# A change to a kernel

A Trainium2 kernel in raw Bass. Each change is traced through the code before it is run; then its result is given, and at the end why.

## The inputs

From the reference program:

~~~python
kernel_name = 'mk_adaln_ffn_d1_seqx_r8_3f3190'
~~~

The reference program's inputs, by name, type and shape:

~~~text
x: float32 [8, 256, 128]
cond_8: float32 [8, 8]
L0_cond_skill_gate: float32 [8, 128, 512]
L0_cond_skill_up: float32 [8, 128, 512]
L0_cond_skill_down: float32 [8, 512, 128]
L0_cond_shared_gate: float32 [128, 512]
L0_cond_shared_up: float32 [128, 512]
L0_cond_shared_down: float32 [512, 128]
L0_ffn_shared_w1: float32 [256, 128]
L0_ffn_shared_w2: float32 [128, 256]
L0_ffn_expert_w1: float32 [8, 256, 128]
L0_ffn_expert_w2: float32 [8, 128, 256]
L0_ffn_router_w: float32 [8, 128]
L0_ffn_ln_gamma: float32 [128]
L0_ffn_ln_beta: float32 [128]
~~~

## The kernel

This version passes the check below. Parts that the changes do not touch are left out, as marked.

~~~python
from contextlib import ExitStack
import concourse.bass as bass
from concourse import mybir
P = 128
ALU = mybir.AluOpType
ACT = mybir.ActivationFunctionType
F32 = mybir.dt.float32
F16 = mybir.dt.float16
U32 = mybir.dt.uint32
AX = mybir.AxisListType.X
WS = 256.0
LN_EPS = 1e-5
MIN_SCALE = 1e-5
def span(start, size):
    return slice(start, start + size) if isinstance(start, int) else bass.ds(start, size)
def moe_adaln_ffn(nc, x, cond, g_w, u_w, d_w, sg_w, su_w, sd_w, fs1, fs2, fe1, fe2, router, gamma, beta, out):
    B, S, D = x.shape
    E, _, I = g_w.shape
    NE, F, _ = fe1.shape
    assert (B, S, D, E, I, NE, F) == (8, 256, P, 8, 512, 8, 256)
    T = B * S
    BT = 2 * S
    NB = T // BT
    NT = BT // P
    NJ = S // P
    W = 3 * I
    SH = E
    NF = NE + 1
    FC = F // P
    K2 = 2
    DOWN_LAG = 3
    SHQ = 2 * B
    NQ = SHQ + 4 * B
    NG = 2
    GB = NB // NG
    GN = GB * NT
    GT = GN + NE - 1
    GU = -(-GT // 4)
    def unit_tiles(j):
        return min(4, GT - (j % GU) * 4)
    UNITS = ([("shared", n) for n in range(GB)] + [("tiles", j) for j in range(GU)]
             + [("shared", n) for n in range(GB, NB)] + [("tiles", j) for j in range(GU, NG * GU)])
    NU = len(UNITS)
    sorted_dram = [nc.dram_tensor(f"sorted_scratch{g}", (GT * P, D), F32, kind="Internal").ap() for g in range(NG)]
    routed_dram = [nc.dram_tensor(f"routed_scratch{g}", (GT * P, D), F32, kind="Internal").ap() for g in range(NG)]
    with ExitStack() as ctx:
        def sb(name, shape, dt=F32):
            return ctx.enter_context(nc.sbuf_tensor(name, shape, dt))
        def sem(name):
            return ctx.enter_context(nc.semaphore(name))
# ... lines 51 to 61 left out
        routerT = sb("routerT", [P, NE])
# ... lines 63 to 71 left out
        SH_SLOT = 4
        SLOTS = [3] + [e // 2 + 1 if e % 2 else e // 2 - 1 for e in range(1, E)]
        region = sb("region", [P, 5 * W])
        w16 = sb("w16", [P, (E + 1) * 2 * W], F16)
        w2q = region[:, 0:NF * F]
        tern1T = region[:, NF * F:NF * F + NF * F // 2].bitcast(F16)
        at = NF * F + NF * F // 2
        hx16 = [region[:, at + r * BT:at + (r + 1) * BT].bitcast(F16).rearrange("p (h t) -> p h t", h=2)
                for r in range(2)]
        at += 2 * BT
        s_sb = [region[:, at + r * BT:at + (r + 1) * BT] for r in range(4)]
        assert at + 4 * BT <= 5 * W
        f1_raw = sb("f1_raw", [P, NF * F])
        f2_raw = sb("f2_raw", [P, NF * F])
        scales = sb("scales", [P, NF * 3])
        sums = sb("sums", [P, NF * 3])
        halves = sb("halves", [P, 2, NF * 3])
        abs_junk = sb("abs_junk", [P, 2 * F], F16)
        above1 = sb("above1", [P, F], F16)
        below1 = sb("below1", [P, F], F16)
        above2 = sb("above2", [P, F])
        below2 = sb("below2", [P, F])
        tern1 = sb("tern1", [P, NF * F], F16)
        g_sb = sb("g_sb", [P, 2, 2 * S])
        a_sb = sb("a_sb", [P, 2, 2 * S])
        a16 = sb("a16", [P, 4, 2, 2 * S], F16)
        shared = sb("shared", [P, T])
        c_sb = sb("c_sb", [P, BT])
# ... lines 100 to 106 left out
        h_all = sb("h_all", [P, T])
# ... lines 108 to 132 left out
        def bank(name):
            return ctx.enter_context(nc.psum_tensor(name, [P, 512], F32))
# ... lines 135 to 137 left out
        ps_a = bank("ps_a")
        ps_b = bank("ps_b")
# ... lines 140 to 167 left out
        ahi_done = sem("ahi_done")
        alo_pool = sem("alo_pool")
        alo_dve = sem("alo_dve")
        down_done = sem("down_done")
# ... lines 172 to 177 left out
        norm_done = sem("norm_done")
        t2_done = sem("t2_done")
        h_done = sem("h_done")
        logits_done = sem("logits_done")
        lmax_done = sem("lmax_done")
        ldif_done = sem("ldif_done")
# ... lines 184 to 188 left out
        slots_ready = sem("slots_ready")
# ... lines 190 to 193 left out
        abs_done = sem("abs_done")
        thr_done = sem("thr_done")
        tstep = sem("tstep")
        tern_done = sem("tern_done")
        wq_done = sem("wq_done")
        tern_in = [sem("tern_in_shared"), sem("tern_in_routed")]
        w2t_done = sem("w2t_done")
        w2_done = sem("w2_done")
# ... lines 202 to 218 left out
        def w_cols(e, part, col):
            return span(e * (2 * W) + (part * W + col), P)
        def raw_cols(slot, part):
            return region[:, span(slot * W + part * I, I)]
        def raw_down(slot):
            return raw_cols(slot, 2).rearrange("p (c d) -> p c d", d=D)
        def w_hi(e, col, size):
            return span(e * (2 * W) + col, size)
        def w_lo(e, col, size):
            return span(e * (2 * W) + (W + col), size)
        def spread(ap, n):
            return ap.unsqueeze(2).broadcast_to([P, ap.shape[1], n])
        def over_rows(ap, n):
            return ap.unsqueeze(1).broadcast_to([P, n, ap.shape[1]])
        def alo_of(Q):
            return (alo_pool, Q + 1) if Q < SHQ else (alo_dve, Q - SHQ + 1)
        def shared_units(u):
            return sum(kind == "shared" for kind, _ in UNITS[:u])
        def tile_units(u):
            return sum(kind == "tiles" for kind, _ in UNITS[:u])
        def unit_rows(j):
            first = j % GU * 4 * P
            return slice(first, first + unit_tiles(j) * P)
        def z_parts(u):
            kind, at = UNITS[u]
            return 2 if kind == "shared" else -(-unit_tiles(at) // 2)
        def z_before(u):
            return 2 * u
        @block.sync
        def _(sp):
            def load_x(n):
                sp.dma_start(x_tok[:, n * BT:(n + 1) * BT].rearrange("p (b r) -> p b r", b=2),
                             x[2 * n:2 * n + 2].rearrange("b (p j) d -> p b (j d)", j=NJ)).then_inc(x_in[n], 16)
            def load_expert(e):
                slot, done = SLOTS[e], expert_in[e % 2]
                if e >= 2:
                    sp.wait_ge(done, 48 * (e // 2))
                users = [at for at in range(e) if SLOTS[at] == slot]
                if slot == SH_SLOT or users:
                    sp.wait_ge(wlo_done, max(users[-1] + 2, 3) if users else 1)
                sp.dma_start(raw_cols(slot, 0), g_w[e]).then_inc(done, 16)
                sp.dma_start(raw_cols(slot, 1), u_w[e]).then_inc(done, 16)
                sp.dma_start(raw_down(slot), d_w[e].rearrange("(c p) d -> p c d", p=P)).then_inc(done, 16)
# ... lines 262 to 272 left out
            for e in range(2, E):
                load_expert(e)
                if e == 3:
                    sp.dma_start(f1_raw[:, 0:F].rearrange("p (c d) -> p c d", d=D),
                                 fs1.rearrange("(c p) d -> p c d", p=P)).then_inc(ffn_in, 16)
                    sp.dma_start(f2_raw[:, 0:F], fs2).then_inc(ffn_in, 16)
                if e == 4:
                    sp.dma_start(f1_raw[:, F:].rearrange("p (c d) -> p c d", d=D),
# ... lines 281 to 289 left out
            for f in range(NF):
                sp.wait_ge(tern_done, f + 1)
                for c in range(FC):
                    cols = slice(f * F + c * P, f * F + (c + 1) * P)
                    sp.dma_start(tern1T[:, cols], tern1[:, cols], transpose=True).then_inc(tern_in[f > 0], 16)
            for j in range(NG * GU):
                g, n = j // GU, unit_tiles(j)
# ... lines 297 to 307 left out
        def _(pe):
# ... lines 309 to 324 left out
            def down(Q, e):
                if Q < SHQ:
                    batch, first, final = Q // 2, Q % 2 == 0, Q % 2 == 1
                    if first and batch >= 2:
                        pe.wait_ge(out_taken, batch - 1)
                    if Q == 0:
                        pe.wait_ge(wlo_done, 1)
                else:
                    batch, first, final = (Q - SHQ) // 4, Q % 4 == 0, Q % 4 == 3
                    if first:
                        pe.wait_ge(out_taken, B + batch - 1)
                alo, count = alo_of(Q)
                pe.wait_ge(alo, count)
                dst = ps_out[batch % 2][:, 0:S]
                for m in range(2):
                    col = 2 * I + (2 * (Q % 2) + m) * P
                    hi, lo = (a16[:, Q % 4, part, m * S:(m + 1) * S] for part in range(2))
                    pe.matmul(dst, w16[:, w_cols(e, 0, col)], hi, start=first and m == 0, stop=False)
                    pe.matmul(dst, w16[:, w_cols(e, 0, col)], lo, start=False, stop=False)
                    last = pe.matmul(dst, w16[:, w_cols(e, 1, col)], hi, start=False, stop=final and m == 1)
                last.then_inc(down_done, 1)
            def x_transpose(n):
                pe.wait_ge(x_in[n], 16)
                if n >= 2:
                    pe.wait_ge(xlo_done, n - 1)
                for t in range(NT):
                    last = pe.transpose(x_bank[n][:, t * P:(t + 1) * P],
                                        x_tok[:, (n * NT + t) * P:(n * NT + t + 1) * P], ident[:, :])
                last.then_inc(xt_done, 1)
            def to_tokens(n):
                pe.wait_ge(out_taken, B + 2 * n + 2)
                if n >= 1:
                    pe.wait_ge(ldif_done, n)
                for t in range(NT):
                    last = pe.transpose(ps_a[:, t * P:(t + 1) * P], c_sb[:, t * P:(t + 1) * P], ident[:, :])
                last.then_inc(t1_done, 1)
            def to_features(n, bank_free, count):
                pe.wait_ge(norm_done, n + 1)
                pe.wait_ge(bank_free, count)
                for t in range(NT):
                    last = pe.transpose(ps_b[:, t * P:(t + 1) * P], norm[:, n * NT + t, :], ident[:, :])
                last.then_inc(t2_done, 1)
            def logits(n):
                pe.wait_ge(h_done, n + 1)
                for t in range(NT):
                    cols = slice((n * NT + t) * P, (n * NT + t + 1) * P)
                    last = pe.matmul(ps_a[:, t * NE:(t + 1) * NE], h_all[:, cols], routerT[:, :],
                                     start=True, stop=True)
                last.then_inc(logits_done, 1)
            def second_weights(k, bank_free, count):
                pe.wait_ge(bank_free, count)
                for f in range(2 * k, min(2 * k + 2, NF)):
                    pe.wait_ge(wq_done, f + 1)
                    for c in range(FC):
                        last = pe.transpose(ps_b[:, (f % 2) * F + c * P:(f % 2) * F + (c + 1) * P],
                                            f2_raw[:, f * F + c * P:f * F + (c + 1) * P], ident[:, :])
                last.then_inc(w2t_done, 1)
            def ranks(g, bank_):
                pe.wait_ge(chosen_done, GB * (g + 1))
                wide = (GN + 1) * NE
                picks = chosen_e[:, g, :, :].rearrange("p t e -> p (t e)")
                pe.matmul(bank_[:, 0:wide], earlier[:, :], picks, start=True, stop=False)
                for s in range(1, GN + 1):
                    last = pe.matmul(bank_[:, s * NE:wide], ones[:, :], picks[:, 0:wide - s * NE], start=False,
                                     stop=s == GN)
                last.then_inc(rank_done, 1)
            def chosen(m):
                at = (m // 2) * 8 + m % 2
                return pe.value_load(top_i[0:1, at:at + 1], min_val=0, max_val=E - 1)
# ... lines 394 to 404 left out
            pe.wait_ge(small_in, 48)
            pe.transpose(ps_b[:, 0:NE], router_sb[:, :], ident[0:NE, 0:NE]).then_inc(rt_ready, 1)
            pe.wait_ge(pick, 2 * B)
            pe.wait_ge(wlo_done, E + 1)
            experts += [chosen(0)] * 2
            for Q in range(SHQ, NQ):
                i, q = divmod(Q - SHQ, 8)
                gate_up(Q, experts[Q])
                if Q % 2 == 1 and Q < NQ - 1:
                    experts += [chosen((Q - SHQ) // 2 + 1)] * 2
                if i >= 2 and q == 0:
                    to_features(i - 2, w2_done, i - 1)
                if i >= 2 and q == 2:
                    logits(i - 2)
                if (i, q) == (1, 2):
                    second_weights(0, rt_copied, 1)
                if (i, q) == (2, 3):
                    second_weights(1, h_done, 1)
                if i >= 1 and q == 4:
                    to_tokens(i - 1)
                if (i, q) == (3, 5):
                    pe.wait_ge(h_done, 2)
                    ranks(0, ps_b)
                if (i, q) == (3, 7):
                    second_weights(2, slots_ready, 1)
                down(Q - DOWN_LAG, experts[Q - DOWN_LAG])
            def sorted_T(j):
                pe.wait_ge(hs_in[j % 2], 16 * (j // 2 + 1))
                if j >= 2:
                    pe.wait_ge(ht_taken, j - 1)
                else:
                    pe.wait_ge(out_taken, 2 * B - 1 + j)
                for t in range(unit_tiles(j)):
                    last = pe.transpose(ps_hT[j % 2][:, t * P:(t + 1) * P], hs_sb[j % 2][:, t, :], ident[:, :])
                last.then_inc(ht_done, 1)
            def expert_of(j, t):
                at = j % GU * 4 + t
                return pe.value_load(tile_e[0:1, j // GU, at:at + 1], min_val=1, max_val=NE)
            tile_experts = {}
            def first_layer(u):
                kind, at = UNITS[u]
                pe.wait_ge(hx_done, u + 1)
                if kind == "tiles":
                    pe.wait_ge(tiles_ready, at // GU + 1)
                    tile_experts[u] = [expert_of(at, t) for t in range(unit_tiles(at))]
                if kind == "shared":
                    pe.wait_ge(tern_in[0], 16 * FC)
                else:
                    pe.wait_ge(tern_in[1], 16 * FC * NE)
                for k in range(2):
                    if u == 0:
                        pe.wait_ge((gelu_done, prod_done)[k], NQ - 1)
                    else:
                        pe.wait_ge(silu_done, z_before(u) + k - 1)
                    if kind == "shared":
                        w = tern1T[:, k * P:(k + 1) * P]
                        for part in range(2):
                            last = pe.matmul(ps_z[k][:, :], w, hx16[u % 2][:, part, :], start=part == 0, stop=part == 1)
                    else:
                        for t in range(2 * k, min(2 * k + 2, unit_tiles(at))):
                            for c in range(FC):
                                w = tern1T[:, bass.ds(tile_experts[u][t] * F + c * P, P)]
                                col = (t % 2) * F + c * P
                                for part in range(2):
                                    last = pe.matmul(ps_z[k][:, col:col + P], w,
                                                     hx16[u % 2][:, part, t * P:(t + 1) * P],
                                                     start=part == 0, stop=part == 1)
                    last.then_inc(z_done, 1)
            def second_layer(u):
                kind, at = UNITS[u]
                pe.wait_ge(w2_done, 1 if u < GB else 5)
                if u < 2:
                    pe.wait_ge((gelu_done, prod_done)[u], NQ)
                elif UNITS[u - 2][0] == "shared":
                    pe.wait_ge(base_done, shared_units(u - 1))
                else:
                    pe.wait_ge(y_copied, tile_units(u - 1))
                pe.wait_ge(silu_done, z_before(u) + 2)
                for t in range(NT if kind == "shared" else unit_tiles(at)):
                    for c in range(FC):
                        if kind == "shared":
                            s = s_sb[(2 * u + c) % 4][:, t * P:(t + 1) * P]
                            w = w2q[:, c * P:(c + 1) * P]
                        else:
                            col = (t % 2) * F + c * P
                            s = s_sb[(2 * u + t // 2) % 4][:, col:col + P]
                            w = w2q[:, bass.ds(tile_experts[u][t] * F + c * P, P)]
                        last = pe.matmul(ps_y[u % 2][:, t * P:(t + 1) * P], s, w, start=c == 0, stop=c == FC - 1)
                last.then_inc(y_done, 1)
            first_layer(0)
            down(NQ - 3, experts[NQ - 3])
            down(NQ - 2, experts[NQ - 2])
            to_features(2, w2_done, 3)
            first_layer(1)
            down(NQ - 1, experts[NQ - 1])
            second_layer(0)
            logits(2)
            second_weights(3, h_done, 3)
            sorted_T(0)
            second_layer(1)
            to_tokens(3)
            second_weights(4, w2_done, 4)
            sorted_T(1)
            first_layer(2)
            sorted_T(2)
            to_features(3, w2_done, 5)
            first_layer(3)
            second_layer(2)
            logits(3)
            sorted_T(3)
            first_layer(4)
            second_layer(3)
            pe.wait_ge(ldif_done, 4)
            ranks(1, ps_a)
            first_layer(5)
            second_layer(4)
            first_layer(6)
            second_layer(5)
            first_layer(7)
            second_layer(6)
            sorted_T(4)
            second_layer(7)
# ... lines 527 to 538 left out
        def _(act):
# ... lines 540 to 544 left out
            def shared_hi(part):
                act.wait_ge(shared_in[part], 16)
                act.activation(w16[:, w_hi(SH, part * I, I)], raw_cols(SH_SLOT, part), ACT.Copy,
                               scale=WS).then_inc(whi_done, 1)
            def x_hi(n):
                act.wait_ge(xt_done, n + 1)
                act.activation(x16[:, 0, n * BT:(n + 1) * BT], x_bank[n][:, :], ACT.Copy).then_inc(xhi_done, 1)
            def expert_hi(e, slot, part, done, loads):
                act.wait_ge(expert_in[done], loads)
                act.activation(w16[:, w_hi(e, part * I, I)], raw_cols(slot, part), ACT.Copy,
                               scale=WS).then_inc(whi_done, 1)
            def gelu(Q):
                act.wait_ge(gate_done, Q + 1)
                if Q >= 2:
                    act.wait_ge(prod_done, Q - 1)
                act.activation(g_sb[:, Q % 2, :], ps_gate[Q % 2][:, :], ACT.Gelu_apprx_tanh,
                               scale=1.0 / WS).then_inc(gelu_done, 1)
            def act_part_hi(Q):
                act.wait_ge(prod_done, Q + 1)
                if Q >= 4:
                    act.wait_ge(down_done, Q - 3)
                act.activation(a16[:, Q % 4, 0, :], a_sb[:, Q % 2, :], ACT.Copy).then_inc(ahi_done, 1)
            shared_hi(0)
            x_hi(0)
# ... lines 569 to 590 left out
            def abs_sums(f):
                if f >= 1:
                    act.wait_ge(abs_done, f)
                for c in range(FC):
                    act.activation(abs_junk[:, c * P:(c + 1) * P], f1_raw[:, (f * FC + c) * P:(f * FC + c + 1) * P],
                                   ACT.Abs, scale=1.0 / D, accum_out=sums[:, 3 * f + c:3 * f + c + 1])
                act.activation(abs_junk[:, F:2 * F], f2_raw[:, f * F:(f + 1) * F], ACT.Abs, scale=1.0 / F,
                               accum_out=sums[:, 3 * f + FC:3 * f + FC + 1]).then_inc(abs_done, 1)
            def second_weights(k):
                cols = slice(2 * k * F, min(2 * k + 2, NF) * F)
                act.wait_ge(w2t_done, k + 1)
                act.activation(w2q[:, cols], ps_b[:, 0:cols.stop - cols.start], ACT.Copy).then_inc(w2_done, 1)
            def normalise(n):
                act.wait_ge(rstd_done, n + 1)
                for t in range(NT):
                    last = act.activation(norm[:, n * NT + t, :], ps_a[:, t * P:(t + 1) * P], ACT.Identity,
                                          bias=shift[:, t:t + 1], scale=rstd[:, t:t + 1])
                last.then_inc(norm_done, 1)
            def features(n):
                act.wait_ge(t2_done, n + 1)
                act.activation(h_all[:, n * BT:(n + 1) * BT], ps_b[:, :], ACT.Identity, bias=beta_sb[:, :],
                               scale=gamma_sb[:, :]).then_inc(h_done, 1)
            act.wait_ge(small_in, 48)
            act.wait_ge(ffn_in, 64)
            act.wait_ge(rt_ready, 1)
            act.activation(routerT[:, :], ps_b[:, 0:NE], ACT.Copy).then_inc(rt_copied, 1)
            abs_sums(0)
            for Q in range(SHQ, NQ):
                i, q = divmod(Q - SHQ, 8)
                gelu(Q)
                act_part_hi(Q - 1)
                if i == 0 and q in (1, 3, 5):
                    abs_sums(q // 2 + 1)
                if i == 1 and q in (1, 3, 7):
                    abs_sums((4, 5, None, 6)[q // 2])
                if i == 2 and q in (1, 3):
                    abs_sums(7 + q // 2)
                if (i, q) == (1, 2):
                    second_weights(0)
                if (i, q) == (2, 3):
                    second_weights(1)
                if (i, q) == (3, 7):
                    second_weights(2)
                if i >= 1 and q == 6:
                    normalise(i - 1)
                if i >= 2 and q == 0:
                    features(i - 2)
            def sorted_features(j):
                n = unit_tiles(j) * P
                act.wait_ge(ht_done, j + 1)
                if j >= 2:
                    act.wait_ge(hx_done, UNITS.index(("tiles", j - 2)) + 1)
                act.activation(hsT[j % 2][:, 0:n], ps_hT[j % 2][:, 0:n], ACT.Identity, bias=beta_sb[:, :],
                               scale=gamma_sb[:, :]).then_inc(ht_taken, 1)
            def expert_of(j, t):
                at = j % GU * 4 + t
                return act.value_load(tile_e[0:1, j // GU, at:at + 1], min_val=1, max_val=NE)
            def silu(u):
                kind, at = UNITS[u]
                if u >= 2:
                    act.wait_ge(y_done, u - 1)
                if kind == "tiles":
                    act.wait_ge(tiles_ready, at // GU + 1)
                    of = [expert_of(at, t) for t in range(unit_tiles(at))]
                for k in range(2):
                    act.wait_ge(z_done, z_before(u) + k + 1)
                    if kind == "shared":
                        last = act.activation(s_sb[(2 * u + k) % 4][:, :], ps_z[k][:, :], ACT.Silu,
                                              scale=scales[:, k:k + 1])
                    else:
                        for t in range(2 * k, min(2 * k + 2, unit_tiles(at))):
                            for c in range(FC):
                                col = (t % 2) * F + c * P
                                last = act.activation(s_sb[(2 * u + k) % 4][:, col:col + P], ps_z[k][:, col:col + P],
                                                      ACT.Silu, scale=scales[:, bass.ds(of[t] * 3 + c, 1)])
                    last.then_inc(silu_done, 1)
            def store_routed(u):
# ... lines 668 to 673 left out
                               ACT.Copy).then_inc(y_copied, 1)
                act.wait_ge(y_copied, j + 1)
                act.dma_start(routed_dram[j // GU][unit_rows(j)].rearrange("(i p) d -> p i d", p=P),
                              y_sb[j % 2][:, 0:n, :]).then_inc(y_stored[j % 2], 16)
            act_part_hi(NQ - 1)
            act.wait_ge(thr_done, NF)
            silu(0)
            features(2)
            silu(1)
            second_weights(3)
            sorted_features(0)
            normalise(3)
            second_weights(4)
            sorted_features(1)
            silu(2)
            sorted_features(2)
            features(3)
            silu(3)
            store_routed(2)
# ... lines 693 to 696 left out
            store_routed(4)
            act.wait_ge(ldif_done, NB)
            act.activation(lth[:, :, :], ldif[:, :, :], ACT.Tanh, scale=0.5).then_inc(gate_tanh, 1)
            silu(6)
# ... lines 701 to 715 left out
        def _(dve):
            def weight_lo(e, slot, part):
                return dve.scalar_tensor_tensor(out=w16[:, w_lo(e, part * I, I)], in0=raw_cols(slot, part),
                                                scalar=WS, in1=w16[:, w_hi(e, part * I, I)],
                                                op0=ALU.mult, op1=ALU.subtract)
            def x_lo(n):
                dve.wait_ge(xhi_done, n + 1)
                dve.tensor_tensor(x16[:, 1, n * BT:(n + 1) * BT], x_bank[n][:, :], x16[:, 0, n * BT:(n + 1) * BT],
                                  ALU.subtract).then_inc(xlo_done, 1)
            for part in range(2):
                dve.wait_ge(whi_done, part + 1)
# ... lines 727 to 731 left out
            for b in range(B):
                dve.max(top_v[:, b, :], cond_sb[:, b, :]).then_inc(pick, 1)
                dve.wait_ge(pick, 2 * b + 1)
                dve.max_index(top_i[:, b * 8:(b + 1) * 8], top_v[:, b, :], cond_sb[:, b, :]).then_inc(pick, 1)
            dve.tensor_tensor(top_d[:, :], top_v[:, :, 1], top_v[:, :, 0], ALU.subtract).then_inc(pick, 1)
            def product(Q, weight):
                dve.wait_ge(gelu_done, Q + 1)
                dve.wait_ge(gu_done, Q + 1)
                if Q >= 2:
                    alo, count = alo_of(Q - 2)
                    dve.wait_ge(alo, count)
                dve.scalar_tensor_tensor(out=a_sb[:, Q % 2, :], in0=g_sb[:, Q % 2, :], scalar=weight,
                                         in1=ps_up[Q % 2][:, :], op0=ALU.mult, op1=ALU.mult).then_inc(prod_done, 1)
            def act_part_lo(Q):
                dve.wait_ge(ahi_done, Q + 1)
                dve.wait_ge(down_done, Q - 3)
                dve.tensor_tensor(a16[:, Q % 4, 1, :], a_sb[:, Q % 2, :], a16[:, Q % 4, 0, :],
                                  ALU.subtract).then_inc(alo_dve, 1)
            def take_shared(b):
                dve.wait_ge(down_done, 2 * b + 2)
                dve.tensor_scalar(shared[:, b * S:(b + 1) * S], ps_out[b % 2][:, 0:S], 1.0 / (WS * WS), None,
                                  ALU.mult).then_inc(out_taken, 1)
            for Q in range(SHQ):
                i, q = divmod(Q, 4)
# ... lines 756 to 785 left out
            def take_batch(b):
                n = b // 2
                dve.wait_ge(down_done, SHQ + 4 * b + 4)
                if b % 2 == 0 and n >= 1:
                    dve.wait_ge(t1_done, n)
                dve.scalar_tensor_tensor(out=c_sb[:, (b % 2) * S:(b % 2 + 1) * S], in0=ps_out[b % 2][:, 0:S],
                                         scalar=1.0 / (WS * WS), in1=shared[:, b * S:(b + 1) * S],
                                         op0=ALU.mult, op1=ALU.add).then_inc(out_taken, 1)
            def statistics(n):
                dve.wait_ge(t1_done, n + 1)
                for t in range(NT):
                    last = dve.bn_stats(stats[:, t, :], ps_a[:, t * P:(t + 1) * P])
                last.then_inc(stats_done, 1)
                dve.wait_ge(stats_done, 2 * n + 1)
                for t in range(NT):
                    last = dve.bn_aggr(mean_var[:, t, :], stats[:, t, :])
                last.then_inc(stats_done, 1)
                dve.wait_ge(stats_done, 2 * n + 2)
                if n >= 1:
                    dve.wait_ge(rstd_done, n)
                dve.tensor_scalar(var_e[:, :], mean_var[:, :, 1], LN_EPS, None, ALU.add)
                dve.tensor_scalar(neg_mean[:, :], mean_var[:, :, 0], -1.0, None, ALU.mult).then_inc(var_done, 1)
            def choose(n):
                g, at = divmod(n, GB)
                lg = ps_a[:, 0:NT * NE].rearrange("p (t e) -> p t e", e=NE)
                mine = ldif[:, n * NT:(n + 1) * NT, :]
                dve.wait_ge(logits_done, n + 1)
                dve.tensor_reduce(lmax[:, :], lg, AX, ALU.max).then_inc(lmax_done, 1)
                dve.wait_ge(lmax_done, n + 1)
                dve.tensor_tensor(mine, lg, spread(lmax[:, :], NE), ALU.subtract).then_inc(ldif_done, 1)
                dve.wait_ge(ldif_done, n + 1)
                dve.scalar_tensor_tensor(out=score[:, :, :], in0=mine, scalar=0.0, in1=rank_desc[:, :, :],
                                         op0=ALU.is_ge, op1=ALU.mult).then_inc(score_done, 1)
                dve.wait_ge(score_done, n + 1)
                dve.tensor_reduce(smax[:, :], score[:, :, :], AX, ALU.max).then_inc(smax_done, 1)
                dve.wait_ge(smax_done, n + 1)
                dve.tensor_tensor(chosen_e[:, g, at * NT:(at + 1) * NT, :], score[:, :, :], spread(smax[:, :], NE),
                                  ALU.is_equal).then_inc(chosen_done, 1)
            SS = 8
            def sort(g, bank_):
                picks = chosen_e[:, g, 0:GN, :]
                rank = bank_[:, 0:GN * NE].rearrange("p (t e) -> p t e", e=NE)
                count = bank_[:, GN * NE:(GN + 1) * NE]
                dve.wait_ge(sort_const, 1)
                dve.wait_ge(rank_done, g + 1)
                dve.tensor_tensor(over[:, :, :], spread(count, GN), tile_start[:, :, :], ALU.is_gt).then_inc(sstep, 1)
                dve.wait_ge(sstep, SS * g + 1)
                dve.tensor_reduce(n_tiles[:, :], over[:, :, :], AX, ALU.add).then_inc(sstep, 1)
                dve.wait_ge(sstep, SS * g + 2)
                dve.tensor_tensor(n_below[:, :, :], over_rows(n_tiles[:, :], NE), below_e[:, :, :],
                                  ALU.mult).then_inc(sstep, 1)
                dve.wait_ge(sstep, SS * g + 3)
                dve.tensor_reduce(first_tile[:, :], n_below[:, :, :], AX, ALU.add).then_inc(sstep, 1)
                dve.wait_ge(sstep, SS * g + 4)
                dve.tensor_tensor(end_tile[:, :], first_tile[:, :], n_tiles[:, :], ALU.add)
                dve.scalar_tensor_tensor(out=place[:, :, :], in0=over_rows(first_tile[:, :], GN), scalar=float(P),
                                         in1=rank, op0=ALU.mult, op1=ALU.add).then_inc(sstep, 1)
                dve.wait_ge(sstep, SS * g + 5)
                dve.tensor_tensor(place[:, :, :], place[:, :, :], picks, ALU.mult).then_inc(sstep, 1)
                dve.wait_ge(sstep, SS * g + 6)
                dve.tensor_tensor(past[:, :, :], tile_no[:, :, :], over_rows(end_tile[:, :], GT), ALU.is_ge)
                dve.tensor_reduce(slot_f[:, :], place[:, :, :], AX, ALU.add).then_inc(sstep, 1)
                dve.wait_ge(sstep, SS * g + 7)
                dve.tensor_scalar(slot_u[:, g, :], slot_f[:, :], 0.0, None,
                                  ALU.add).then_inc(slots_ready, 1)
                dve.tensor_reduce(tile_f[:, :], past[:, :, :], AX, ALU.add).then_inc(sstep, 1)
                dve.wait_ge(sstep, SS * g + 8)
                dve.tensor_scalar(tile_e[:, g, :], tile_f[:, :], float(NE - 1), 1.0, ALU.min,
                                  ALU.add).then_inc(tiles_ready, 1)
            def split(u):
                kind, at = UNITS[u]
                dst = hx16[u % 2]
                if kind == "shared":
                    n, src = BT, h_all[:, at * BT:(at + 1) * BT]
                    dve.wait_ge(h_done, at + 1)
                else:
                    n = unit_tiles(at) * P
                    src = hsT[at % 2][:, 0:n]
                    dve.wait_ge(ht_taken, at + 1)
                if u >= 2:
                    dve.wait_ge(z_done, z_before(u - 1))
                dve.tensor_copy(dst[:, 0, 0:n], src).then_inc(hx_hi, 1)
                dve.wait_ge(hx_hi, u + 1)
                dve.tensor_tensor(dst[:, 1, 0:n], src, dst[:, 0, 0:n], ALU.subtract).then_inc(hx_done, 1)
            def add_shared(u):
                n = UNITS[u][1]
                mine = x_tok[:, n * BT:(n + 1) * BT]
                dve.wait_ge(y_done, u + 1)
                dve.tensor_tensor(mine, ps_y[u % 2][:, :], mine, ALU.add).then_inc(base_done, 1)
            dve.wait_ge(pick, 2 * B + 2)
            for Q in range(SHQ, NQ):
                i, q = divmod(Q - SHQ, 8)
                b = (Q - SHQ) // 4
                product(Q, mix_w[:, 2 * b + q // 2 % 2:2 * b + q // 2 % 2 + 1])
                if Q > SHQ:
                    act_part_lo(Q - 1)
                if Q in (SHQ + 1, SHQ + 3):
                    take_shared(B - 2 + (Q - SHQ) // 2)
                if i >= 2 and q == 2:
                    choose(i - 2)
                if i >= 1 and q == 2:
                    take_batch(2 * i - 1)
                if i >= 1 and q == 5:
                    statistics(i - 1)
                if (i, q) == (3, 6):
                    sort(0, ps_b)
                if (i, q) == (2, 6):
                    split(0)
                if (i, q) == (3, 1):
                    split(1)
                if q == 7:
                    take_batch(2 * i)
            act_part_lo(NQ - 1)
            take_batch(B - 1)
            choose(2)
            add_shared(0)
            statistics(3)
            split(2)
            split(3)
            add_shared(1)
            split(4)
            choose(3)
            split(5)
            sort(1, ps_a)
            split(6)
            split(7)
            dve.wait_ge(gate_tanh, 1)
            dve.tensor_scalar(lden[:, :, :], lth[:, :, :], -1.0, 1.0, ALU.mult, ALU.add).then_inc(gstep, 1)
            dve.wait_ge(gstep, 1)
            dve.reciprocal(lden[:, :, :], lden[:, :, :]).then_inc(gstep, 1)
            dve.wait_ge(gstep, 2)
            dve.scalar_tensor_tensor(out=lex[:, :, :], in0=lth[:, :, :], scalar=1.0, in1=lden[:, :, :],
                                     op0=ALU.add, op1=ALU.mult).then_inc(gstep, 1)
            dve.wait_ge(gstep, 3)
            dve.tensor_reduce(lsum[:, :], lex[:, :, :], AX, ALU.add).then_inc(gstep, 1)
            dve.wait_ge(gstep, 4)
            dve.reciprocal(prob[:, :], lsum[:, :]).then_inc(prob_done, 1)
            def finish(n):
                dve.wait_ge(base_done, NB)
                dve.wait_ge(prob_done, 1)
                dve.wait_ge(gathered[n // GB], 16 * GN)
                for t in range(n * NT, (n + 1) * NT):
                    mine = x_tok[:, t * P:(t + 1) * P]
                    last = dve.scalar_tensor_tensor(out=mine, in0=routed[:, t, :], scalar=prob[:, t:t + 1], in1=mine,
                                                    op0=ALU.mult, op1=ALU.add)
                last.then_inc(out_ready, 1)
# ... lines 932 to 940 left out
        def _(pool):
# ... lines 942 to 956 left out
                      allow_small_or_imprecise_dtypes=True)
            pool.wait_ge(const_step, 5)
            pool.affine_select(out=earlier[:, :], in_=ones[:, :], compare_op=ALU.is_gt, fill=0.0, base=0,
                               pattern=[[1, P]], channel_multiplier=-1)
            pool.affine_select(out=below_e[:, :, :], in_=below_e[:, :, :], compare_op=ALU.is_gt, fill=0.0, base=0,
                               pattern=[[1, NE], [-1, NE]], channel_multiplier=0).then_inc(sort_const, 1)
            pool.wait_ge(expert_in[0], 48)
            pool.tensor_scalar(w16[:, w_hi(0, 0, W)], region[:, SLOTS[0] * W:(SLOTS[0] + 1) * W], WS, None,
                               ALU.mult).then_inc(e0_hi, 1)
            for Q in range(SHQ):
                pool.wait_ge(ahi_done, Q + 1)
                if Q >= 4:
                    pool.wait_ge(down_done, Q - 3)
                pool.tensor_tensor(a16[:, Q % 4, 1, :], a_sb[:, Q % 2, :], a16[:, Q % 4, 0, :],
                                   ALU.subtract).then_inc(alo_pool, 1)
            def round_first(f):
                all3 = slice(3 * f, 3 * f + 3)
                pool.wait_ge(abs_done, f + 1)
                pool.tensor_scalar(scales[:, all3], sums[:, all3], MIN_SCALE, None, ALU.max).then_inc(tstep, 1)
                pool.wait_ge(tstep, 3 * f + 1)
                for sign in range(2):
                    last = pool.tensor_scalar(halves[:, sign, all3], scales[:, all3], 0.5 - sign, None, ALU.mult)
                last.then_inc(thr_done, 1)
                pool.wait_ge(thr_done, f + 1)
                for sign, (dst, op) in enumerate(((above1, ALU.is_gt), (below1, ALU.is_lt))):
                    for c in range(FC):
                        cols = slice(f * F + c * P, f * F + (c + 1) * P)
                        last = pool.tensor_scalar(dst[:, c * P:(c + 1) * P], f1_raw[:, cols],
                                                  halves[:, sign, 3 * f + c:3 * f + c + 1], None, op)
                last.then_inc(tstep, 1)
                pool.wait_ge(tstep, 3 * f + 2)
                pool.tensor_tensor(tern1[:, f * F:(f + 1) * F], above1[:, :], below1[:, :],
                                   ALU.subtract).then_inc(tern_done, 1)
                pool.wait_ge(tern_done, f + 1)
            def round_second(f):
                two = slice(3 * f + FC, 3 * f + 3)
                f2 = f2_raw[:, f * F:(f + 1) * F]
                for sign, (dst, op) in enumerate(((above2, ALU.is_gt), (below2, ALU.is_lt))):
                    last = pool.tensor_scalar(dst[:, :], f2, halves[:, sign, two], scales[:, two], op, ALU.mult)
                last.then_inc(tstep, 1)
                pool.wait_ge(tstep, 3 * f + 3)
                pool.tensor_tensor(f2, above2[:, :], below2[:, :], ALU.subtract).then_inc(wq_done, 1)
                pool.wait_ge(wq_done, f + 1)
            def deviation(n):
                pool.wait_ge(var_done, n + 1)
                if n >= 1:
                    pool.wait_ge(norm_done, n)
                pool.tensor_tensor(rstd[:, :], var_e[:, :], neg_half[:, :], ALU.pow).then_inc(pow_done, 1)
                pool.wait_ge(pow_done, n + 1)
                pool.tensor_tensor(shift[:, :], neg_mean[:, :], rstd[:, :], ALU.mult).then_inc(rstd_done, 1)
                pool.wait_ge(rstd_done, n + 1)
            def scatter(g):
                pool.wait_ge(slots_ready, g + 1)
                pool.wait_ge(norm_done, GB * (g + 1))
                pool.wait_ge(cleared, 16 * NG)
                for t in range(GN):
                    pool.indirect_dma_start(out=sorted_dram[g],
                                            out_offset=bass.IndirectOffsetOnAxis(ap=slot_u[:, g, t:t + 1], axis=0),
                                            in_=norm[:, g * GN + t, :], in_offset=None).then_inc(scattered[g], 16)
            def gather(g):
                last = (g + 1) * GU - 1
                pool.wait_ge(y_stored[last % 2], 16 * (last // 2 + 1))
                pool.wait_ge(y_stored[(last - 1) % 2], 16 * ((last - 1) // 2 + 1))
                for t in range(GN):
                    pool.indirect_dma_start(out=routed[:, g * GN + t, :], out_offset=None, in_=routed_dram[g],
                                            in_offset=bass.IndirectOffsetOnAxis(ap=slot_u[:, g, t:t + 1], axis=0)
                                            ).then_inc(gathered[g], 16)
            for f in range(NF):
                round_first(f)
                if f in (3, 5, 7):
                    deviation((f - 3) // 2)
                round_second(f)
            scatter(0)
            deviation(3)
            scatter(1)
            gather(0)
            gather(1)
_INS = ["x", "cond_8", "L0_cond_skill_gate", "L0_cond_skill_up", "L0_cond_skill_down", "L0_cond_shared_gate",
        "L0_cond_shared_up", "L0_cond_shared_down", "L0_ffn_shared_w1", "L0_ffn_shared_w2", "L0_ffn_expert_w1",
        "L0_ffn_expert_w2", "L0_ffn_router_w", "L0_ffn_ln_gamma", "L0_ffn_ln_beta"]
def kernel(**inputs):
# ... lines 1038 to 1042 left out
    for name in _INS:
        a = np.ascontiguousarray(inputs[name])
        arrays[f"in_{name}"] = a
        args.append(nc.dram_tensor(f"in_{name}", a.shape, mybir.dt.from_np(a.dtype), kind="ExternalInput").ap())
    out = nc.dram_tensor("out", arrays["in_x"].shape, F32, kind="ExternalOutput").ap()
# ... lines 1048 to 1051 left out
~~~

## The check

Each version is built for the chip and then run in the instruction-level simulator with its race detector on. The run must end, and the outputs must be finite and agree with the reference within bounds. A version can fail by a data race, a semaphore race, a deadlock, NaN or inf, wrong values, a read of memory that it has not written, or a refusal by the build. The simulator fills memory that was never written with NaN and refuses most reads of bytes that still belong to an earlier tile.

## Change 1, to the kernel above

~~~diff
--- before.py
+++ after.py
@@ -31,6 +31,7 @@
     DOWN_LAG = 3
     SHQ = 2 * B
     NQ = SHQ + 4 * B
+    LO_POOL = NQ - 4
     NG = 2
     GB = NB // NG
     GN = GB * NT
@@ -87,7 +88,6 @@
         sums = sb("sums", [P, NF * 3])
         halves = sb("halves", [P, 2, NF * 3])
         abs_junk = sb("abs_junk", [P, 2 * F], F16)
-        above1 = sb("above1", [P, F], F16)
         below1 = sb("below1", [P, F], F16)
         above2 = sb("above2", [P, F])
         below2 = sb("below2", [P, F])
@@ -231,7 +231,7 @@
         def over_rows(ap, n):
             return ap.unsqueeze(1).broadcast_to([P, n, ap.shape[1]])
         def alo_of(Q):
-            return (alo_pool, Q + 1) if Q < SHQ else (alo_dve, Q - SHQ + 1)
+            return (alo_pool, Q + 1) if Q < LO_POOL else (alo_dve, Q - LO_POOL + 1)
         def shared_units(u):
             return sum(kind == "shared" for kind, _ in UNITS[:u])
         def tile_units(u):
@@ -354,7 +354,7 @@
             def to_tokens(n):
                 pe.wait_ge(out_taken, B + 2 * n + 2)
                 if n >= 1:
-                    pe.wait_ge(ldif_done, n)
+                    pe.wait_ge(norm_done, n)
                 for t in range(NT):
                     last = pe.transpose(ps_a[:, t * P:(t + 1) * P], c_sb[:, t * P:(t + 1) * P], ident[:, :])
                 last.then_inc(t1_done, 1)
@@ -368,7 +368,7 @@
                 pe.wait_ge(h_done, n + 1)
                 for t in range(NT):
                     cols = slice((n * NT + t) * P, (n * NT + t + 1) * P)
-                    last = pe.matmul(ps_a[:, t * NE:(t + 1) * NE], h_all[:, cols], routerT[:, :],
+                    last = pe.matmul(ps_b[:, t * NE:(t + 1) * NE], h_all[:, cols], routerT[:, :],
                                      start=True, stop=True)
                 last.then_inc(logits_done, 1)
             def second_weights(k, bank_free, count):
@@ -413,20 +413,21 @@
                 if Q % 2 == 1 and Q < NQ - 1:
                     experts += [chosen((Q - SHQ) // 2 + 1)] * 2
                 if i >= 2 and q == 0:
-                    to_features(i - 2, w2_done, i - 1)
+                    to_features(i - 2, w2_done, 2 * i - 3)
                 if i >= 2 and q == 2:
                     logits(i - 2)
                 if (i, q) == (1, 2):
                     second_weights(0, rt_copied, 1)
                 if (i, q) == (2, 3):
-                    second_weights(1, h_done, 1)
+                    second_weights(1, ldif_done, 1)
                 if i >= 1 and q == 4:
                     to_tokens(i - 1)
-                if (i, q) == (3, 5):
-                    pe.wait_ge(h_done, 2)
+                if (i, q) == (2, 5):
+                    second_weights(2, w2_done, 2)
+                if (i, q) == (3, 4):
                     ranks(0, ps_b)
                 if (i, q) == (3, 7):
-                    second_weights(2, slots_ready, 1)
+                    second_weights(3, slots_ready, 1)
                 down(Q - DOWN_LAG, experts[Q - DOWN_LAG])
             def sorted_T(j):
                 pe.wait_ge(hs_in[j % 2], 16 * (j // 2 + 1))
@@ -494,16 +495,15 @@
             first_layer(0)
             down(NQ - 3, experts[NQ - 3])
             down(NQ - 2, experts[NQ - 2])
-            to_features(2, w2_done, 3)
+            to_features(2, w2_done, 4)
             first_layer(1)
             down(NQ - 1, experts[NQ - 1])
             second_layer(0)
             logits(2)
-            second_weights(3, h_done, 3)
             sorted_T(0)
             second_layer(1)
             to_tokens(3)
-            second_weights(4, w2_done, 4)
+            second_weights(4, ldif_done, 3)
             sorted_T(1)
             first_layer(2)
             sorted_T(2)
@@ -514,7 +514,6 @@
             sorted_T(3)
             first_layer(4)
             second_layer(3)
-            pe.wait_ge(ldif_done, 4)
             ranks(1, ps_a)
             first_layer(5)
             second_layer(4)
@@ -629,8 +628,10 @@
                     second_weights(0)
                 if (i, q) == (2, 3):
                     second_weights(1)
+                if (i, q) == (2, 5):
+                    second_weights(2)
                 if (i, q) == (3, 7):
-                    second_weights(2)
+                    second_weights(3)
                 if i >= 1 and q == 6:
                     normalise(i - 1)
                 if i >= 2 and q == 0:
@@ -680,7 +681,6 @@
             silu(0)
             features(2)
             silu(1)
-            second_weights(3)
             sorted_features(0)
             normalise(3)
             second_weights(4)
@@ -807,7 +807,7 @@
                 dve.tensor_scalar(neg_mean[:, :], mean_var[:, :, 0], -1.0, None, ALU.mult).then_inc(var_done, 1)
             def choose(n):
                 g, at = divmod(n, GB)
-                lg = ps_a[:, 0:NT * NE].rearrange("p (t e) -> p t e", e=NE)
+                lg = ps_b[:, 0:NT * NE].rearrange("p (t e) -> p t e", e=NE)
                 mine = ldif[:, n * NT:(n + 1) * NT, :]
                 dve.wait_ge(logits_done, n + 1)
                 dve.tensor_reduce(lmax[:, :], lg, AX, ALU.max).then_inc(lmax_done, 1)
@@ -872,12 +872,46 @@
                 mine = x_tok[:, n * BT:(n + 1) * BT]
                 dve.wait_ge(y_done, u + 1)
                 dve.tensor_tensor(mine, ps_y[u % 2][:, :], mine, ALU.add).then_inc(base_done, 1)
+            def thresholds(f):
+                all3 = slice(3 * f, 3 * f + 3)
+                dve.wait_ge(abs_done, f + 1)
+                dve.tensor_scalar(scales[:, all3], sums[:, all3], MIN_SCALE, None, ALU.max).then_inc(tstep, 1)
+                dve.wait_ge(tstep, 3 * f + 1)
+                for sign in range(2):
+                    last = dve.tensor_scalar(halves[:, sign, all3], scales[:, all3], 0.5 - sign, None, ALU.mult)
+                last.then_inc(thr_done, 1)
+                dve.wait_ge(thr_done, f + 1)
+            def round_first(f):
+                thresholds(f)
+                for c in range(FC):
+                    last = dve.tensor_scalar(below1[:, c * P:(c + 1) * P],
+                                             f1_raw[:, f * F + c * P:f * F + (c + 1) * P],
+                                             halves[:, 1, 3 * f + c:3 * f + c + 1], None, ALU.is_lt)
+                last.then_inc(tstep, 1)
+                dve.wait_ge(tstep, 3 * f + 2)
+                for c in range(FC):
+                    cols = slice(f * F + c * P, f * F + (c + 1) * P)
+                    last = dve.scalar_tensor_tensor(out=tern1[:, cols], in0=f1_raw[:, cols],
+                                                    scalar=halves[:, 0, 3 * f + c:3 * f + c + 1],
+                                                    in1=below1[:, c * P:(c + 1) * P], op0=ALU.is_gt, op1=ALU.subtract)
+                last.then_inc(tern_done, 1)
+                dve.wait_ge(tern_done, f + 1)
+            def round_second(f):
+                two = slice(3 * f + FC, 3 * f + 3)
+                f2 = f2_raw[:, f * F:(f + 1) * F]
+                for sign, (dst, op) in enumerate(((above2, ALU.is_gt), (below2, ALU.is_lt))):
+                    last = dve.tensor_scalar(dst[:, :], f2, halves[:, sign, two], scales[:, two], op, ALU.mult)
+                last.then_inc(tstep, 1)
+                dve.wait_ge(tstep, 3 * f + 3)
+                dve.tensor_tensor(f2, above2[:, :], below2[:, :], ALU.subtract).then_inc(wq_done, 1)
+                dve.wait_ge(wq_done, f + 1)
+            pieces = [(0, q) for q in range(2, 8)] + [(i, q) for i in (1, 2) for q in (0, 1, 3, 5, 6, 7)]
             dve.wait_ge(pick, 2 * B + 2)
             for Q in range(SHQ, NQ):
                 i, q = divmod(Q - SHQ, 8)
                 b = (Q - SHQ) // 4
                 product(Q, mix_w[:, 2 * b + q // 2 % 2:2 * b + q // 2 % 2 + 1])
-                if Q > SHQ:
+                if Q > LO_POOL:
                     act_part_lo(Q - 1)
                 if Q in (SHQ + 1, SHQ + 3):
                     take_shared(B - 2 + (Q - SHQ) // 2)
@@ -885,9 +919,9 @@
                     choose(i - 2)
                 if i >= 1 and q == 2:
                     take_batch(2 * i - 1)
-                if i >= 1 and q == 5:
+                if i >= 1 and q == 4:
                     statistics(i - 1)
-                if (i, q) == (3, 6):
+                if (i, q) == (3, 5):
                     sort(0, ps_b)
                 if (i, q) == (2, 6):
                     split(0)
@@ -895,6 +929,9 @@
                     split(1)
                 if q == 7:
                     take_batch(2 * i)
+                if (i, q) in pieces:
+                    f, second = divmod(pieces.index((i, q)), 2)
+                    (round_second if second else round_first)(f)
             act_part_lo(NQ - 1)
             take_batch(B - 1)
             choose(2)
@@ -963,40 +1000,6 @@
             pool.wait_ge(expert_in[0], 48)
             pool.tensor_scalar(w16[:, w_hi(0, 0, W)], region[:, SLOTS[0] * W:(SLOTS[0] + 1) * W], WS, None,
                                ALU.mult).then_inc(e0_hi, 1)
-            for Q in range(SHQ):
-                pool.wait_ge(ahi_done, Q + 1)
-                if Q >= 4:
-                    pool.wait_ge(down_done, Q - 3)
-                pool.tensor_tensor(a16[:, Q % 4, 1, :], a_sb[:, Q % 2, :], a16[:, Q % 4, 0, :],
-                                   ALU.subtract).then_inc(alo_pool, 1)
-            def round_first(f):
-                all3 = slice(3 * f, 3 * f + 3)
-                pool.wait_ge(abs_done, f + 1)
-                pool.tensor_scalar(scales[:, all3], sums[:, all3], MIN_SCALE, None, ALU.max).then_inc(tstep, 1)
-                pool.wait_ge(tstep, 3 * f + 1)
-                for sign in range(2):
-                    last = pool.tensor_scalar(halves[:, sign, all3], scales[:, all3], 0.5 - sign, None, ALU.mult)
-                last.then_inc(thr_done, 1)
-                pool.wait_ge(thr_done, f + 1)
-                for sign, (dst, op) in enumerate(((above1, ALU.is_gt), (below1, ALU.is_lt))):
-                    for c in range(FC):
-                        cols = slice(f * F + c * P, f * F + (c + 1) * P)
-                        last = pool.tensor_scalar(dst[:, c * P:(c + 1) * P], f1_raw[:, cols],
-                                                  halves[:, sign, 3 * f + c:3 * f + c + 1], None, op)
-                last.then_inc(tstep, 1)
-                pool.wait_ge(tstep, 3 * f + 2)
-                pool.tensor_tensor(tern1[:, f * F:(f + 1) * F], above1[:, :], below1[:, :],
-                                   ALU.subtract).then_inc(tern_done, 1)
-                pool.wait_ge(tern_done, f + 1)
-            def round_second(f):
-                two = slice(3 * f + FC, 3 * f + 3)
-                f2 = f2_raw[:, f * F:(f + 1) * F]
-                for sign, (dst, op) in enumerate(((above2, ALU.is_gt), (below2, ALU.is_lt))):
-                    last = pool.tensor_scalar(dst[:, :], f2, halves[:, sign, two], scales[:, two], op, ALU.mult)
-                last.then_inc(tstep, 1)
-                pool.wait_ge(tstep, 3 * f + 3)
-                pool.tensor_tensor(f2, above2[:, :], below2[:, :], ALU.subtract).then_inc(wq_done, 1)
-                pool.wait_ge(wq_done, f + 1)
             def deviation(n):
                 pool.wait_ge(var_done, n + 1)
                 if n >= 1:
@@ -1021,11 +1024,16 @@
                     pool.indirect_dma_start(out=routed[:, g * GN + t, :], out_offset=None, in_=routed_dram[g],
                                             in_offset=bass.IndirectOffsetOnAxis(ap=slot_u[:, g, t:t + 1], axis=0)
                                             ).then_inc(gathered[g], 16)
-            for f in range(NF):
-                round_first(f)
-                if f in (3, 5, 7):
-                    deviation((f - 3) // 2)
-                round_second(f)
+            for Q in range(LO_POOL):
+                i, q = divmod(Q - SHQ, 8)
+                pool.wait_ge(ahi_done, Q + 1)
+                if Q >= 4:
+                    pool.wait_ge(down_done, Q - 3)
+                pool.tensor_tensor(a16[:, Q % 4, 1, :], a_sb[:, Q % 2, :], a16[:, Q % 4, 0, :],
+                                   ALU.subtract).then_inc(alo_pool, 1)
+                if i in (1, 2) and q == 4:
+                    deviation(i - 1)
+            deviation(2)
             scatter(0)
             deviation(3)
             scatter(1)
~~~

### Trace

1. Hunks in order:
 - `LO_POOL = NQ - 4` is new; `above1` goes; `alo_of` splits at LO_POOL, not SHQ (alo_pool, alo_dve).
 - `to_tokens` (ps_a) waits norm_done instead of ldif_done; `logits` writes ps_b.
 - The PE loop gets new waits or places for to_features, second_weights(1), (2), (3) and ranks(0) (ps_b, w2_done, ldif_done, chosen_done, slots_ready).
 - In the PE tail, second_weights(3) is gone, second_weights(4) waits ldif_done 3, and a `ldif_done, 4` wait before ranks(1) is dropped.
 - ACT's second_weights calls move to match.
 - `choose` reads ps_b; DVE gains thresholds, round_first and round_second (scales, halves, below1, tern1, f2_raw; tstep, thr_done, tern_done, wq_done) plus the `pieces` schedule; statistics and sort(0) move one q earlier.
 - Pool loses the rounding and runs the low halves for Q < 44, with deviation(0..2) among and after them.

2. Constants: SHQ=16, NQ=48, LO_POOL=44, which is (i,q)=(3,4). NF=9, FC=2, GB=2, NG=2. `pieces` has 6+12=18 entries = 2·NF, so every f gets both halves once: f0..2 in i=0, f3..5 in i=1, f6..8 in i=2. For f6..8 the pairs are (2,0),(2,1); (2,3),(2,5); (2,6),(2,7).

3. Is the low half covered exactly once per Q? Pool does 0..43, incrementing alo_pool to 44. DVE does `if Q > LO_POOL: act_part_lo(Q - 1)`, so Q=45,46,47 give 44,45,46, and the tail gives 47. alo_dve reaches 4, and `alo_of(47)` asks for 4. product(46) waits alo_dve 1, incremented at Q=45 on the same engine; product(47) waits 2, incremented at Q=46. product(45) asks alo_pool 44. Each a16 write waits `down_done, Q - 3`, and each a_sb overwrite waits alo of Q-2. Each semaphore has one producer engine, so no wait can be met by a foreign increment.

4. ps_b, use by use:
 - The router transpose is read by ACT (rt_copied 1), then second_weights(0).
 - to_features(0) at (2,0) waits w2_done 2·2-3=1.
 - logits(0) waits h_done 1, so features(0) has read ps_b. second_weights(1) waits ldif_done 1. `choose` reads ps_b in the lmax reduce and in the ldif subtract, and the second waits for the first, so both reads are over.
 - second_weights(2) at (2,5) waits w2_done 2; to_features(1) at (3,0) waits 3; logits(1) waits h_done 2.
 - ranks(0) waits `chosen_done` 2, which follows ldif_done 2. The dropped h_done 2 wait is implied by logits(1).
 - second_weights(3) waits slots_ready 1. sort reads `count` in its first step and `rank` before sstep 5; slots_ready follows sstep 7.
 - to_features(2) waits w2_done 4, logits(2) h_done 3, second_weights(4) ldif_done 3, to_features(3) w2_done 5, logits(3) h_done 4.
 Every change of owner has a wait, as the per bank and quadrant guarding in the Trainium skill's PSUM page demands.

5. ps_a: with logits gone its readers are bn_stats and normalise. Is norm_done n enough before to_tokens(n)? normalise(n-1) waits rstd_done n, behind var_done n, behind stats_done for the bn_stats reads. Both readers are covered. ranks(1, ps_a) waits chosen_done 4; that needs logits 4, h_done 4, t2_done 4 and norm_done 4. The removed wait was redundant.

6. Can the PE, ACT and DVE calls at equal (i,q) wait in a circle?
 - second_weights(1) at (2,3) needs DVE choose(0) at (2,2), needing logits(0) from PE (2,2), needing features(0) on ACT (2,0), needing t2 from PE (2,0), needing normalise(0) at ACT (1,6), needing Pool deviation(0) after Q=28, needing statistics(0) at DVE (1,4), needing to_tokens(0) at PE (1,4). That wants out_taken 10: eight shared, take_batch(0) at (0,7) and take_batch(1) at (1,2), whose last down is 23, done by PE at (1,2). Everything points backwards.
 - Pool's alo for 28 needs ahi 29 from ACT (1,5), before normalise at (1,6).
 - second_weights(2) at PE (2,5) wants w2_done 2 from ACT (2,3) and wq_done 6, reached at DVE (1,7).
 - second_weights(3) wants wq_done 8, at (2,5), and slots_ready from DVE (3,5), whose rank_done comes from PE (3,4).
 - statistics(2) at DVE (3,4) wants to_tokens(2), which precedes ranks(0) in PE's (3,4) and needs out_taken 14 (take_batch(5) at (3,2)) and norm_done 2 (ACT (2,6)).
 - Pool ends its loop at (3,3), then deviation(2); ACT takes normalise(2) at (3,6). The loop's last ahi 44 comes from ACT (3,4), earlier than that.
 - `gate_up` is partly unseen and is not altered.

7. abs_done on DVE: f0 is before ACT's loop; f1,2,3 come from ACT (0,1),(0,3),(0,5), used at DVE (0,4),(0,6),(1,0). f4,5 come from (1,1),(1,3), used at (1,3),(1,6). f6 from (1,7) is used at (2,0); f7 from (2,1) at (2,3); f8 from (2,3) at (2,6). At ACT (2,3), abs_sums(8) is issued before second_weights(1). No later ACT call is needed by an earlier DVE one.

8. The rounding itself: first step, scales, `tstep` 3f+1; halves, `thr_done` f+1, then a wait; below1, `tstep` 3f+2, a wait; then `(f1 > halves[0]) - below1` into tern1. With 0.5-sign giving +0.5 and -0.5, this is above minus below, as before. round_second brings tstep to 3f+3 and waits before subtracting in place, then waits wq_done. The Vector page warns that its drain does not make same-engine read-after-write safe; each dependent pair here has a semaphore wait between. Reuse of below1, above2 and below2 follows waits for their previous readers. Scalars are [P,1] fp32, one dtype in each instruction, and all operands are SBUF starting at partition 0. `scalar_tensor_tensor` with fp16 in1 matches the form weight_lo already uses.

9. Does moving rounding start the tern1T DMA, or w2q, over raw weights still being read in `region`? round_first(0) is at DVE (0,2), after product, which waits gu_done from a PE that has passed `wlo_done, E + 1`. So tern_done carries completion of all low-half reads. w2q is written after w2t_done, also from that PE. f1_raw and f2_raw readers wait abs_done, which follows ACT's `ffn_in, 64`. tern_done, thr_done and wq_done keep the same totals for SP, ACT and PE.

10. Removed Pool block: its waits were ahi_done and down_done (both retained in the longer loop) and abs_done/tstep/thr_done (moved to DVE). rstd and shift still wait norm_done n before overwriting; var_e waits rstd_done n. scatter(0) retains slots_ready 1 and norm_done 2. For Q<16 the divmod gives i negative, so no early deviation fires. Nothing printed uses above1 any more.

11. Tail: PE's sorted_T(0) precedes second_weights(4); ACT's sorted_features(0), normalise(3), second_weights(4) matches it. normalise(3) needs to_tokens(3), which wants norm_done 3 and out_taken 16, from take_batch(7) on DVE before choose(2). choose(2) gets logits(2) before them. The order is consistent.

12. No fault was found. The riskiest new access is the logits sharing ps_b with weight transposes; `second_weights(1, ldif_done, 1)` and its sister counts close it. The forecast is a pass, with remaining doubt on the unseen lines and the finely interleaved schedule.

Verdict before the run: it passes the check (chance of passing: 88 in 100).

### Result

The version passed the check. It also gave the right result on a Trainium2 chip.

## Why change 1 passed

A near version deadlocked:

~~~text
DeadlockException: Deadlock detected!
simulate(): machine quiescent with 9 timeline(s) still parked — deadlock:
  Core 0: ACT waits for PL, PL waits for ACT.
  Core 0: ACT is stuck at I-5411 (Activation, kernel.py:607): rstd_done (Sem139) is 0 and must be >= 1. PL I-7211 (TensorTensor, kernel.py:1011) would add 1, but comes 3 instructions after I-7206, where PL is stuck; 3 more instructions would add to it.
  Core 0: PL is stuck at I-7206 (EventSemaphore, just before kernel.py:1034): ahi_done (Sem130) is 30 and must be >= 31. ACT I-5420 (Activation, kernel.py:567) would add 1, but comes 7 instructions after I-5411, where ACT is stuck; 17 more instructions would add to it.
[cut]
~~~

From that version to this one (the hunks that bear on the fault; 10 others are left out):

~~~diff
--- before.py
+++ after.py
@@ -1034,5 +1032,5 @@
                 pool.tensor_tensor(a16[:, Q % 4, 1, :], a_sb[:, Q % 2, :], a16[:, Q % 4, 0, :],
                                    ALU.subtract).then_inc(alo_pool, 1)
-                if i in (1, 2) and q == 6:
+                if i in (1, 2) and q == 4:
                     deviation(i - 1)
             deviation(2)
~~~

Pool now takes the low halves for Q up to 43, and each needs `pool.wait_ge(ahi_done, Q + 1)`, while ACT's `normalise` needs rstd_done from Pool's `deviation`. The two engines therefore wait on each other, and the position of `deviation` decides whether those waits form a circle.

At (1,6), Q=30, ACT issues `gelu(Q)`, `act_part_hi(Q - 1)` (ahi_done 30), then `normalise(0)`. Only at Q=31 would it issue `act_part_hi(30)` (ahi_done 31).

The near version had `q == 6`, so Pool had to finish Q=30, which waits for ahi_done 31, before `deviation(0)`. Its message shows this pair: ACT I-5411 holds at rstd_done 0 of 1, and PL I-7206 at ahi_done 30 of 31.

With `if i in (1, 2) and q == 4:` Pool reaches `deviation(0)` after Q=28. That needs only ahi_done 29, which ACT gives at (1,5), before `normalise(0)`. The same holds at i=2: Q=36 needs 37, given at (2,5). For the third, Pool ends at Q=43 needing 44, given at (3,4), before `normalise(2)` at (3,6).

The rule comes from the code's program order and the message: an engine stuck at a wait never reaches its own later increment.

The trace in hindsight. The forecast was right. Step 6 decided it: it set "Pool's alo for 28 needs ahi 29 from ACT (1,5), before normalise at (1,6)", which is the pair the near version's message names. No conclusion was false, but some lists were incomplete: step 5's readers of ps_a leave out, among others, `sort(1, ps_a)`, which reads the ranks there after the last normalise, and step 10's removed Pool waits leave out those on tern_done and wq_done, which moved to DVE with the rounding. Step 9 rested partly on left-out lines: that gu_done comes from a PE past `wlo_done, E + 1` depends on `gate_up`, whose body is not printed. The pass settles, for the simulator, the doubt about the finely interleaved schedule and the shared ps_b. The chip run separately gave the right result.

To carry over. When work that waits on another engine's per-iteration semaphore moves into the loop of an engine that also feeds that engine, compute the count needed before each feeding step. Check that the other engine issues that increment before the wait which the step feeds.
